# A change to a kernel

A Trainium2 kernel in raw Bass. Each change is traced through the code before it is run; then its result is given, and at the end why.

## The inputs

From the reference program:

~~~python
kernel_name = 'mk_conv_seq_d1_conv_nchw512_r2_243efe'
_drawn_inputs = setup_inputs
def setup_inputs(seed: int=0):
    np.random.seed(seed)
    _w = jnp.asarray
    def _rec_inputs():
        import jax
        import jax.numpy as jnp
        _gk = jax.random.key(seed)
        x = -9.26e-05 + 0.9999 * jax.random.normal(jax.random.fold_in(_gk, 1), (32, 256, 48, 48), jnp.float32)
        return x
    x = _rec_inputs()
    def _L0_conv_setup():
        import jax, jax.numpy as jnp
        import numpy as np
        G = 32
        EPS = 1e-05
        N_ITER = 10
        def isqrt_newton_schulz(A, num_iters):
            B, dim, _ = A.shape
            normA = jnp.linalg.norm(A.reshape(B, -1), axis=1)[:, None, None]
            Y = A / normA
            I = jnp.eye(dim, dtype=A.dtype)[None]
            Z = jnp.broadcast_to(I, A.shape)
            for _ in range(num_iters):
                T = 0.5 * (3.0 * I - Z @ Y)
                Y = Y @ T
                Z = T @ Z
            return Z / jnp.sqrt(normA)
        key = jax.random.key(seed)
        kx, kw, kb = jax.random.split(key, 3)
        x = jax.random.normal(kx, (32, 256, 48, 48), dtype=jnp.float32)
        weight1 = jnp.eye(G, dtype=jnp.float32)[None] + 0.01 * jax.random.normal(kw, (1, G, G), dtype=jnp.float32)
        bias1 = 0.01 * jax.random.normal(kb, (1, G, 1), dtype=jnp.float32)
        return {'x': x, 'weight1': weight1, 'bias1': bias1}
    _L0_conv_all = _L0_conv_setup()
    _L0_conv_in = {k: v for k, v in _L0_conv_all.items() if k in ('weight1', 'bias1')}
    del _L0_conv_all
    return {'x': x, 'L0_conv_weight1': _L0_conv_in['weight1'], 'L0_conv_bias1': _L0_conv_in['bias1']}
def setup_inputs(seed=0):
    import zlib
    import numpy as np
    out = dict(_drawn_inputs(seed))
    spreads = {}
    factors = {'L0_conv_bias1': 5.583}
    for name, (base, spread) in spreads.items():
        noise = np.random.default_rng([zlib.crc32(name.encode()), seed]).standard_normal(out[name].shape)
        drawn = base * np.exp(spread * noise) if base else spread * noise
        out[name] = jnp.asarray(drawn.astype(out[name].dtype))
    for name, factor in factors.items():
        out[name] = (out[name] * factor).astype(out[name].dtype)
    return out
~~~

## The kernel

This version passes the check below. Lines that stand in the diff are not repeated here, as marked.

~~~python
from contextlib import ExitStack
import concourse.bass as bass
from concourse import mybir
FP32 = mybir.dt.float32
FP32R = mybir.dt.float32r
ALU = mybir.AluOpType
ACT = mybir.ActivationFunctionType
AX = mybir.AxisListType
IMAGES, CHANNELS, PIXELS = 32, 256, 48 * 48
G = 32
P = 128
BLOCKS = P // G
HALVES = CHANNELS // P
# ... lines 14 to 36 stand in the diff
    x_v = x.rearrange("n (h p) a b -> n p h (a b)", h=HALVES)
    out_v = out.rearrange("n (h p) a b -> n p h (a b)", h=HALVES)
    ctx = ExitStack()
    with ctx:
        def sb(name, shape, dt=FP32):
            return ctx.enter_context(nc.sbuf_tensor(name, shape, dt))
        def pb(name, shape):
            return ctx.enter_context(nc.psum_tensor(name, shape, FP32))
        def sem(name):
            return ctx.enter_context(nc.semaphore(name))
        xs = [sb(f"image{i}", [P, HALVES, PIXELS]) for i in range(SLOTS)]
        xt = [sb(f"transposed{i}", [P, PIECE]) for i in range(PIECES)]
        parts = [sb(f"parts{i}", [P, 2, PIECE], FP32R) for i in range(IMAGE_PIECES)]
        junk = sb("junk", [P, SHIFT_PIXELS], mybir.dt.bfloat16)
        eye = sb("eye", [P, P])
        eye_col = sb("eye_col", [P, G])
# ... lines 53 to 81 stand in the diff
        y_ps = pb("y_ps", [P, 2, 2 * BANK])
        chain_ps = pb("chain_ps", [P, BANK])
        shift_ps = pb("shift_ps", [P, BANK])
        consts_in = sem("consts_in")
        loaded = [sem(f"loaded{i}") for i in range(SLOTS)]
        stored = [[sem(f"stored{i}_{h}") for h in range(HALVES)] for i in range(SLOTS)]
        eye_ready = sem("eye_ready")
        setup_pool = sem("setup_pool")
        setup_dve = sem("setup_dve")
        consts_ready = sem("consts_ready")
        summed = sem("summed")
        shift_ready = sem("shift_ready")
        shift_copied = sem("shift_copied")
        centred = sem("centred")
        transposed = sem("transposed")
        high_ready = sem("high_ready")
        low_dve = sem("low_dve")
        low_pool = sem("low_pool")
        cov_done = sem("cov_done")
        cov_read = sem("cov_read")
        stats_ready = sem("stats_ready")
        chain_pe = sem("chain_pe")
        chain_dve = sem("chain_dve")
        chain_act = sem("chain_act")
# ... lines 106 to 127 stand in the diff
                sp.dma_start(w_nat[G * b:G * (b + 1), :], weight[0]).then_inc(consts_in, 16)
                sp.dma_start(b_col[G * b:G * (b + 1), :], bias[0]).then_inc(consts_in, 16)
# ... lines 130 to 136 stand in the diff
                        sp.dma_start(xs[n][:, h, :], x_v[bass.ds(SLOTS * r + SLOTS + n, 1), :, h, :].rearrange("o p s -> p (o s)")).then_inc(loaded[n], 16)
        @block.gpsimd
        def _(pool):
            nc.gpsimd.memset(eye[:], 0.0).then_inc(setup_pool, 1)
            pool.wait_ge(setup_pool, 1)
            nc.gpsimd.affine_select(out=eye[:], in_=eye[:], compare_op=ALU.not_equal, fill=1.0, base=0,
                                    pattern=[[-1, P]], channel_multiplier=1).then_inc(eye_ready, 1)
            def low_parts(n):
                for c in range(IMAGE_PIECES):
                    if c % PIECES < POOL_PIECES:
                        pool.wait_ge(high_ready, IMAGE_PIECES * n + c + 1)
                        nc.gpsimd.tensor_tensor(parts[c][:, 1, :], xt[c % PIECES][:], parts[c][:, 0, :].bitcast(FP32),
                                                ALU.subtract).then_inc(low_pool, 1)
            with pool.Fori(0, IMAGES) as n:
# ... lines 151 to 208 stand in the diff
                    act.wait_ge(stored[n][h], 16 * (IMAGES // SLOTS))
        @block.vector
        def _(dve):
            done = [0]
            def then(ins):
                done[0] += 1
# ... lines 215 to 234 stand in the diff
                     + [low_pool] * POOL_PIECES + [low_dve] * (PIECES - POOL_PIECES))
# ... lines 236 to 274 stand in the diff
                    def link(ins):
                        at[0] += 1
# ... lines 277 to 283 stand in the diff
                                                            op0=ALU.mult, op1=ALU.subtract))
                        link(nc.vector.scalar_tensor_tensor(out=cov[:], in0=neg_cov[:], scalar=-1.0, in1=eps_eye[:],
                                                            op0=ALU.mult, op1=ALU.add))
# ... lines 287 to 293 stand in the diff
                                                            op0=ALU.mult, op1=ALU.add))
# ... lines 295 to 360 stand in the diff
                        nc.tensor.matmul(sums, crossed, mean_col[:], start=False, stop=True)
                        nc.tensor.matmul(chain_ps[rows, C_COV + G:C_COV + G + HALVES], mean_col[:], rests, start=True, stop=True)
                        for h in range(HALVES):
                            ins = nc.tensor.matmul(chain_ps[rows, C_OUTER:C_OUTER + G],
                                                   rests[:, h:h + 1].to_broadcast([P, G]), mean_col[:],
                                                   start=h == 0, stop=h == HALVES - 1)
# ... lines 367 to 442 stand in the diff
    import concourse.bacc as bacc
    from concourse.bass_utils import run_bass_kernel_spmd
    nc = bacc.Bacc("TRN2", target_bir_lowering=False, num_devices=1)
    arrays = {"x": np.ascontiguousarray(x), "weight1": np.ascontiguousarray(L0_conv_weight1),
              "bias1": np.ascontiguousarray(L0_conv_bias1)}
    ins = [nc.dram_tensor(name, a.shape, mybir.dt.from_np(a.dtype), kind="ExternalInput").ap()
           for name, a in arrays.items()]
    out = nc.dram_tensor("y", arrays["x"].shape, FP32, kind="ExternalOutput").ap()
    whiten(nc, *ins, out)
    return run_bass_kernel_spmd(nc, [arrays], core_ids=[0]).results[0]["y"]
~~~

## The check

Each version is built for the chip and then run in the instruction-level simulator with its race detector on. The run must end, and the outputs must be finite and agree with the reference within bounds. A version can fail by a data race, a semaphore race, a deadlock, NaN or inf, wrong values, a read of memory that it has not written, or a refusal by the build. The simulator fills memory that was never written with NaN and refuses most reads of bytes that still belong to an earlier tile.

## Change 1, to the kernel above

~~~diff
--- before.py
+++ after.py
@@ -14,23 +14,25 @@
 SAMPLES = CHANNELS // G * PIXELS
 EPS = 1e-5
 NEWTON = 10
-BATCH = BLOCKS
-BATCHES = IMAGES // BATCH
-SLOTS = 2 * BATCH
+PAIR = 2
+PAIRS = IMAGES // PAIR
+SLOTS = 8
+PERIOD = SLOTS // PAIR
+Q = PAIR * G
 SHIFT_PIXELS = PIXELS // 2
 PIECES = 3
 PIECE = PIXELS // PIECES
 IMAGE_PIECES = HALVES * PIECES
 PIECE_BLOCKS = PIECE // P
 POOL_PIECES = 2
-SHIFT_AT = 3 * PIECE_BLOCKS
+SHIFT_AT = 2
 BANK = 512
 GATHER, NORM, FIRST_NEWTON = 0, 1, 2
 FOLD, SPREAD, OFFSET = FIRST_NEWTON + 2 * NEWTON, FIRST_NEWTON + 2 * NEWTON + 1, FIRST_NEWTON + 2 * NEWTON + 2
 PE_STEPS = OFFSET + 1
 DVE_OPS = [5, 8] + [1, 1] * NEWTON + [5, 2, 1]
 DVE_TOTAL = sum(DVE_OPS)
-C_COV, C_OUTER, C_NORM, C_PRODUCT, C_NEXT, C_SPREAD, C_OFFSET = 0, G + HALVES, 2 * G + HALVES, 0, 2 * P, 0, 2 * P
+C_COV, C_OUTER, C_NORM, C_PRODUCT, C_NEXT, C_SPREAD, C_OFFSET = 0, G + HALVES, 2 * G + HALVES, 0, 2 * Q, 0, 2 * Q
 def dve_after(step):
     return sum(DVE_OPS[:step + 1])
 def whiten(nc, x, weight, bias, out):
@@ -53,29 +55,30 @@
         mean_col = sb("mean_col", [P, G])
         shift_mat = sb("shift_mat", [P, P])
         blocks = sb("blocks", [P, BLOCKS, G])
-        pick = sb("pick", [P, BATCH, BLOCKS, G])
-        eps_eye = sb("eps_eye", [P, G])
-        eye15 = sb("eye15", [P, 2, P])
+        pick = sb("pick", [Q, PAIR, BLOCKS, G])
+        eps_eye = sb("eps_eye", [Q, G])
+        eye15 = sb("eye15", [Q, 2, Q])
         w_nat = sb("w_nat", [P, G])
         w_t = sb("w_t", [P, G])
         b_col = sb("b_col", [P, 1])
         shift_sum = sb("shift_sum", [P, 2])
         shift = sb("shift", [P, 2])
         masked = sb("masked", [P, 2, BLOCKS, G])
-        stats = sb("stats", [P, 2, BATCH, 2 * G + HALVES])
-        gathered = sb("gathered", [P, C_NORM])
-        d_col = sb("d_col", [P, 1])
-        neg_cov = sb("neg_cov", [P, G])
-        cov = sb("cov", [P, G])
-        cov_sq = sb("cov_sq", [P, G])
-        col = sb("col", [P, 12])
-        y_start = sb("y_start", [P, 1, G])
-        yz = sb("yz", [P, 2, P])
-        tu = sb("tu", [P, 2, P])
-        folded = sb("folded", [P, G + 1])
-        apply_w = sb("apply_w", [P, BATCH, BLOCKS, G])
-        d_rep = sb("d_rep", [P, BATCH])
-        y_bias = sb("y_bias", [P, BATCH])
+        stats = sb("stats", [P, 2, PAIR, 2 * G + HALVES])
+        gathered = sb("gathered", [Q, C_NORM])
+        d_col = sb("d_col", [Q, 1])
+        neg_cov = sb("neg_cov", [Q, G])
+        cov = sb("cov", [Q, G])
+        cov_sq = sb("cov_sq", [Q, G])
+        col_all = sb("col", [P, 11])
+        yz_all = sb("yz", [P, 2, Q])
+        tu_all = sb("tu", [P, 2, Q])
+        col, yz, tu = col_all[0:Q, :], yz_all[0:Q], tu_all[0:Q]
+        y_start = sb("y_start", [Q, 1, G])
+        folded = sb("folded", [Q, G + 1])
+        apply_w = sb("apply_w", [P, 2, PAIR, BLOCKS, G])
+        d_rep = sb("d_rep", [P, PAIR])
+        y_bias = sb("y_bias", [P, 2, PAIR])
         credits = sb("credits", [P, 16])
         ROW, N2, ROOT, RECIP, TWICE, HALF_RN, RN, ROOT2, RECIP2, TWICE2, RSQ = (col[:, i:i + 1] for i in range(11))
         cov_ps = pb("cov_ps", [P, 2, BANK])
@@ -106,22 +109,28 @@
         y_done = sem("y_done")
         y_read = sem("y_read")
         block = ctx.enter_context(nc.Block())
-        def phases(eng, phase):
-            phase(0, None, 0, 0, None)
-            with eng.Fori(0, BATCHES // 2 - 1) as r:
-                phase(2 * r + 1, 2 * r, 1, r, r)
-                phase(2 * r + 2, 2 * r + 1, 0, r + 1, r)
-            last = BATCHES // 2 - 1
-            phase(BATCHES - 1, BATCHES - 2, 1, last, last)
-            phase(None, BATCHES - 1, 0, None, last)
+        def exists(r, c):
+            return not isinstance(r, int) or 0 <= c < PAIRS
+        def image(r, c, i):
+            return PAIR * PERIOD * r + PAIR * c + i
+        def slot_of(c, i):
+            return PAIR * (c % PERIOD) + i
+        def later(c, i, d):
+            return c + (i + d) // PAIR, (i + d) % PAIR
         def wait_low(eng, half, o, ahead):
             if o < POOL_PIECES:
                 eng.wait_ge(low_pool, POOL_PIECES * (half + ahead) + o + 1)
             else:
                 eng.wait_ge(low_dve, (PIECES - POOL_PIECES) * (half + ahead) + o - POOL_PIECES + 1)
-        def later(k, i, d):
-            k, i = k + (i + d) // BATCH, (i + d) % BATCH
-            return (k, i) if not isinstance(k, int) or k < BATCHES else None
+        def phases(eng, phase):
+            steady = (PAIRS - 4) // PERIOD
+            for c in range(2):
+                phase(0, c)
+            with eng.Fori(0, steady) as r:
+                for c in range(2, 2 + PERIOD):
+                    phase(r, c)
+            for c in range(2 + PERIOD * steady, PAIRS + 2):
+                phase(0, c)
         @block.sync
         def _(sp):
             for b in range(BLOCKS):
@@ -130,7 +139,7 @@
             for n in range(SLOTS):
                 for h in range(HALVES):
                     sp.dma_start(xs[n][:, h, :], x_v[n, :, h, :]).then_inc(loaded[n], 16)
-            with sp.Fori(0, BATCHES // 2 - 1) as r:
+            with sp.Fori(0, IMAGES // SLOTS - 1) as r:
                 for n in range(SLOTS):
                     for h in range(HALVES):
                         sp.wait_ge(stored[n][h], 16 * r + 16)
@@ -151,58 +160,59 @@
                 low_parts(n)
         @block.scalar
         def _(act):
-            def centre(k, use, parity, i):
-                n = BATCH * k + i
-                slot = xs[BATCH * parity + i]
-                act.wait_ge(loaded[BATCH * parity + i], 32 * use + 32)
-                nc.scalar.activation(junk[:], slot[:, 0, 0:SHIFT_PIXELS], ACT.Identity,
-                                     accum_out=shift_sum[:, i % 2:i % 2 + 1]).then_inc(summed, 1)
-                act.wait_ge(shift_ready, n + 1)
-                nc.scalar.copy(shift[:, i % 2:i % 2 + 1], shift_ps[:, 0:1]).then_inc(shift_copied, 1)
-                act.wait_ge(shift_copied, n + 1 + 1)
+            def sum_shift(r, c, i):
+                n = image(r, c, i)
+                act.wait_ge(loaded[slot_of(c, i)], 32 * (r + c // PERIOD) + 32)
+                nc.scalar.activation(junk[:], xs[slot_of(c, i)][:, 0, 0:SHIFT_PIXELS], ACT.Identity,
+                                     accum_out=shift_sum[:, i:i + 1]).then_inc(summed, 1)
+            def centre(r, c, i, h):
+                n = image(r, c, i)
+                if h == 0:
+                    act.wait_ge(shift_ready, n + 1)
+                    nc.scalar.copy(shift[:, i:i + 1], shift_ps[:, 0:1]).then_inc(shift_copied, 1)
+                    act.wait_ge(shift_copied, n + 1 + 1)
+                slot = xs[slot_of(c, i)]
+                nc.scalar.activation(slot[:, h, :], slot[:, h, :], ACT.Identity, bias=shift[:, i:i + 1],
+                                     accum_out=stats[:, c % 2, i, 2 * G + h:2 * G + h + 1]).then_inc(centred, 1)
+            def output(r, c, i, q):
+                m = IMAGE_PIECES * image(r, c, i) + q
+                h, o = q // PIECES, q % PIECES * PIECE
+                if i == 0 and q == 0:
+                    act.wait_ge(chain_dve, DVE_TOTAL * (PERIOD * r + c) + DVE_TOTAL)
+                act.wait_ge(y_done, m + 1)
+                slot = xs[slot_of(c, i)]
+                nc.scalar.activation(slot[:, h, o:o + PIECE], y_ps[:, q % 2, 0:PIECE], ACT.Identity,
+                                     bias=y_bias[:, c % 2, i:i + 1]).then_inc(y_read, 1)
+                if q % PIECES == PIECES - 1:
+                    act.wait_ge(y_read, m + 1 + 2)
+                    n = image(r, c, i)
+                    dst = out_v[n, :, h, :] if isinstance(n, int) else out_v[bass.ds(n, 1), :, h, :].rearrange("o p s -> p (o s)")
+                    act.dma_start(dst, slot[:, h, :]).then_inc(stored[slot_of(c, i)][h], 16)
+            def roots(r, c):
+                s = PERIOD * r + c
+                act.wait_ge(chain_dve, DVE_TOTAL * s + dve_after(GATHER) + 1)
+                nc.scalar.activation(ROOT, N2, ACT.Sqrt).then_inc(chain_act, 1)
+                act.wait_ge(chain_dve, DVE_TOTAL * s + dve_after(GATHER) + 5)
+                nc.scalar.activation(ROOT2, RN, ACT.Sqrt).then_inc(chain_act, 1)
+            def phase(r, c):
+                for i in range(PAIR):
+                    ahead = later(c, i, 2)
+                    for q in range(IMAGE_PIECES):
+                        if exists(r, c - 2):
+                            output(r, c - 2, i, q)
+                        if q == 0 and i == 0 and exists(r, c - 1):
+                            roots(r, c - 1)
+                        if exists(r, ahead[0]):
+                            if q == 0:
+                                sum_shift(r, *ahead)
+                            elif q == SHIFT_AT:
+                                centre(r, *ahead, 0)
+                            elif q == SHIFT_AT + 2:
+                                centre(r, *ahead, 1)
+            for i in range(PAIR):
+                sum_shift(0, 0, i)
                 for h in range(HALVES):
-                    ins = nc.scalar.activation(slot[:, h, :], slot[:, h, :], ACT.Identity,
-                                               bias=shift[:, i % 2:i % 2 + 1],
-                                               accum_out=stats[:, parity, i, 2 * G + h:2 * G + h + 1])
-                    ins.then_inc(centred, 1)
-            def output(s, parity, i):
-                n = BATCH * s + i
-                slot = xs[BATCH * parity + i]
-                for c in range(IMAGE_PIECES):
-                    h, o = c // PIECES, c % PIECES * PIECE
-                    if i == 0 and c == 0:
-                        act.wait_ge(chain_dve, DVE_TOTAL * s + DVE_TOTAL)
-                    act.wait_ge(y_done, IMAGE_PIECES * n + c + 1)
-                    nc.scalar.activation(slot[:, h, o:o + PIECE], y_ps[:, c % 2, 0:PIECE], ACT.Identity,
-                                         bias=y_bias[:, i:i + 1]).then_inc(y_read, 1)
-                    if c % PIECES == PIECES - 1:
-                        act.wait_ge(y_read, IMAGE_PIECES * n + c + 1 + 2)
-                        act.dma_start(out_at(n, h), slot[:, h, :]).then_inc(stored[BATCH * parity + i][h], 16)
-            def out_at(n, h):
-                if isinstance(n, int):
-                    return out_v[n, :, h, :]
-                return out_v[bass.ds(n, 1), :, h, :].rearrange("o p s -> p (o s)")
-            def phase(k, s, parity, k_use, s_use):
-                if s is not None:
-                    act.wait_ge(chain_dve, DVE_TOTAL * s + dve_after(GATHER) + 1)
-                    nc.scalar.activation(ROOT, N2, ACT.Sqrt).then_inc(chain_act, 1)
-                    act.wait_ge(chain_dve, DVE_TOTAL * s + dve_after(GATHER) + 5)
-                    nc.scalar.activation(ROOT2, RN, ACT.Sqrt).then_inc(chain_act, 1)
-                for i in range(BATCH):
-                    if i >= 2 and s is not None:
-                        output(s, 1 - parity, i - 2)
-                        if i == 3:
-                            output(s, 1 - parity, 2)
-                    following = None if k is None else later(k, i, 2)
-                    if following:
-                        if i < BATCH - 2:
-                            centre(k, k_use, parity, i + 2)
-                        else:
-                            centre(k + 1, k_use + parity, 1 - parity, i + 2 - BATCH)
-                if s is not None:
-                    output(s, 1 - parity, 3)
-            centre(0, 0, 0, 0)
-            centre(0, 0, 0, 1)
+                    centre(0, 0, i, h)
             phases(act, phase)
             for n in range(SLOTS):
                 for h in range(HALVES):
@@ -215,20 +225,21 @@
                 ins.then_inc(setup_dve, 1)
                 dve.wait_ge(setup_dve, done[0])
             dve.wait_ge(eye_ready, 1)
-            then(nc.vector.memset(blocks[:], 0.0))
+            for padded in (col_all, yz_all, tu_all, blocks):
+                then(nc.vector.memset(padded[:], 0.0))
             for b in range(BLOCKS):
                 rows = slice(G * b, G * (b + 1))
                 then(nc.vector.memset(blocks[rows, b, :], 1.0))
                 then(nc.vector.tensor_copy(eye_col[rows, :], eye[rows, rows]))
             then(nc.vector.tensor_scalar(mean_col[:], eye_col[:], 1.0 / SAMPLES, None, ALU.mult))
-            then(nc.vector.tensor_scalar(eps_eye[:], eye_col[:], EPS, None, ALU.mult))
+            then(nc.vector.tensor_scalar(eps_eye[:], eye_col[0:Q, :], EPS, None, ALU.mult))
             for b in range(BLOCKS):
                 then(nc.vector.tensor_scalar(shift_mat[:, G * b:G * (b + 1)], eye_col[:],
                                              -1.0 / (BLOCKS * SHIFT_PIXELS), None, ALU.mult))
-                for i in range(BATCH):
-                    then(nc.vector.tensor_copy(pick[:, i, b, :], eye[:, G * i:G * (i + 1)]))
+                for i in range(PAIR):
+                    then(nc.vector.tensor_copy(pick[:, i, b, :], eye[0:Q, G * i:G * (i + 1)]))
             for m in range(2):
-                then(nc.vector.tensor_scalar(eye15[:, m, :], eye[:], 1.5, None, ALU.mult))
+                then(nc.vector.tensor_scalar(eye15[:, m, :], eye[0:Q, 0:Q], 1.5, None, ALU.mult))
             dve.wait_ge(consts_in, 16 * 2 * BLOCKS)
             then(nc.vector.transpose(w_t[:], w_nat[:]))
             ahead = ([shift_copied, stats_ready] + [cov_read, y_read] * 2 + [cov_done] * IMAGE_PIECES
@@ -236,39 +247,39 @@
             for i, free in enumerate(ahead):
                 nc.vector.memset(credits[:, i:i + 1], 0.0).then_inc(free, 1)
             nc.vector.memset(credits[:, len(ahead):len(ahead) + 1], 0.0).then_inc(consts_ready, 1)
-            def transpose(k, parity, i, c):
-                m = IMAGE_PIECES * (BATCH * k + i) + c
-                h, o = c // PIECES, c % PIECES
-                half = HALVES * (BATCH * k + i) + h
+            def transpose(r, c, i, q):
+                h, o = q // PIECES, q % PIECES
+                half = HALVES * image(r, c, i) + h
                 if o == 0:
                     dve.wait_ge(centred, half + 1)
                 wait_low(dve, half, o, 0)
-                nc.vector.transpose(xt[o][:], xs[BATCH * parity + i][:, h, PIECE * o:PIECE * (o + 1)]).then_inc(transposed, 1)
-            def split(k, i, c):
-                m = IMAGE_PIECES * (BATCH * k + i) + c
-                o = c % PIECES
+                nc.vector.transpose(xt[o][:], xs[slot_of(c, i)][:, h, PIECE * o:PIECE * (o + 1)]).then_inc(transposed, 1)
+            def split(r, c, i, q):
+                m = IMAGE_PIECES * image(r, c, i) + q
+                o = q % PIECES
                 dve.wait_ge(transposed, m + 1)
                 dve.wait_ge(cov_done, m + 1)
-                nc.vector.tensor_copy(parts[c][:, 0, :], xt[o][:]).then_inc(high_ready, 1)
+                nc.vector.tensor_copy(parts[q][:, 0, :], xt[o][:]).then_inc(high_ready, 1)
                 if o >= POOL_PIECES:
                     dve.wait_ge(high_ready, m + 1)
-                    nc.vector.tensor_tensor(parts[c][:, 1, :], xt[o][:], parts[c][:, 0, :].bitcast(FP32),
+                    nc.vector.tensor_tensor(parts[q][:, 1, :], xt[o][:], parts[q][:, 0, :].bitcast(FP32),
                                             ALU.subtract).then_inc(low_dve, 1)
-            def covariance_out(k, parity, i):
-                n = BATCH * k + i
+            def covariance_out(r, c, i):
+                n = image(r, c, i)
                 dve.wait_ge(cov_done, IMAGE_PIECES * (n + 1) + IMAGE_PIECES)
                 dve.wait_ge(stats_ready, n + 1)
-                nc.vector.tensor_tensor(masked[:], cov_ps[:, i % 2, 0:2 * P].rearrange("p (m b g) -> p m b g", m=2, b=BLOCKS),
+                nc.vector.tensor_tensor(masked[:], cov_ps[:, i, 0:2 * P].rearrange("p (m b g) -> p m b g", m=2, b=BLOCKS),
                                         blocks[:].unsqueeze(1).to_broadcast([P, 2, BLOCKS, G]), ALU.mult).then_inc(cov_read, 1)
                 dve.wait_ge(cov_read, n + 1 + 2)
-                nc.vector.tensor_reduce(stats[:, parity, i, 0:2 * G].rearrange("p (m g) -> p m g", m=2),
+                nc.vector.tensor_reduce(stats[:, c % 2, i, 0:2 * G].rearrange("p (m g) -> p m g", m=2),
                                         masked[:].rearrange("p m b g -> p m g b"),
                                         AX.X, ALU.add).then_inc(stats_ready, 1)
-            def diagonal(dst, src, n):
+            def diagonal(dst, src, n, rows, count):
                 return nc.vector.tensor_tensor(
-                    dst, src.unsqueeze(2).to_broadcast([P, n, BLOCKS, G]),
-                    blocks[:].unsqueeze(1).to_broadcast([P, n, BLOCKS, G]), ALU.mult)
-            def chain(s, first, last):
+                    dst, src.unsqueeze(2).to_broadcast([rows, n, count, G]),
+                    blocks[0:rows, 0:count, :].unsqueeze(1).to_broadcast([rows, n, count, G]), ALU.mult)
+            def chain(r, c, first, last):
+                s = PERIOD * r + c
                 for t in range(first, last):
                     at = [dve_after(t - 1) if t else 0]
                     dve.wait_ge(chain_pe, PE_STEPS * s + t + 1)
@@ -277,7 +288,7 @@
                         ins.then_inc(chain_dve, 1)
                         dve.wait_ge(chain_dve, DVE_TOTAL * s + at[0])
                     if t == GATHER:
-                        link(nc.vector.tensor_copy(gathered[:], chain_ps[:, 0:C_NORM]))
+                        link(nc.vector.tensor_copy(gathered[:], chain_ps[0:Q, 0:C_NORM]))
                         link(nc.vector.tensor_tensor(d_col[:], gathered[:, G:G + 1], gathered[:, G + 1:G + 2], ALU.add))
                         link(nc.vector.scalar_tensor_tensor(out=neg_cov[:], in0=gathered[:, C_OUTER:C_OUTER + G],
                                                             scalar=d_col[:, 0:1], in1=gathered[:, 0:G],
@@ -287,7 +298,7 @@
                         link(nc.vector.scalar_tensor_tensor(out=cov_sq[:], in0=cov[:], scalar=1.0, in1=cov[:],
                                                             op0=ALU.mult, op1=ALU.mult, accum_out=ROW))
                     elif t == NORM:
-                        link(nc.vector.tensor_copy(N2, chain_ps[:, C_NORM:C_NORM + 1]))
+                        link(nc.vector.tensor_copy(N2, chain_ps[0:Q, C_NORM:C_NORM + 1]))
                         dve.wait_ge(chain_act, 2 * s + 1)
                         link(nc.vector.reciprocal(RECIP, ROOT))
                         link(nc.vector.scalar_tensor_tensor(out=TWICE, in0=N2, scalar=RECIP, in1=ROOT,
@@ -295,66 +306,68 @@
                         link(nc.vector.reciprocal(HALF_RN, TWICE))
                         link(nc.vector.tensor_scalar(RN, HALF_RN, 2.0, None, ALU.mult))
                         link(nc.vector.tensor_scalar(y_start[:, 0, :], cov[:], RN, None, ALU.mult))
-                        link(diagonal(yz[:, 0:1, :].rearrange("p m (b g) -> p m b g", b=BLOCKS), y_start[:], 1))
-                        link(nc.vector.tensor_copy(yz[:, 1, :], eye[:]))
+                        link(diagonal(yz[:, 0:1, :].rearrange("p m (b g) -> p m b g", b=PAIR), y_start[:], 1, Q, PAIR))
+                        link(nc.vector.tensor_copy(yz[:, 1, :], eye[0:Q, 0:Q]))
                     elif t < FOLD and (t - FIRST_NEWTON) % 2 == 0:
                         link(nc.vector.scalar_tensor_tensor(
-                            out=tu[:], in0=chain_ps[:, C_PRODUCT:C_PRODUCT + 2 * P].rearrange("p (m g) -> p m g", m=2),
+                            out=tu, in0=chain_ps[0:Q, C_PRODUCT:C_PRODUCT + 2 * Q].rearrange("p (m g) -> p m g", m=2),
                             scalar=-0.5, in1=eye15[:], op0=ALU.mult, op1=ALU.add))
                     elif t < FOLD:
-                        link(nc.vector.tensor_copy(yz[:], chain_ps[:, C_NEXT:C_NEXT + 2 * P].rearrange("p (m g) -> p m g", m=2)))
+                        link(nc.vector.tensor_copy(yz, chain_ps[0:Q, C_NEXT:C_NEXT + 2 * Q].rearrange("p (m g) -> p m g", m=2)))
                     elif t == FOLD:
                         dve.wait_ge(chain_act, 2 * s + 2)
                         link(nc.vector.reciprocal(RECIP2, ROOT2))
                         link(nc.vector.scalar_tensor_tensor(out=TWICE2, in0=RN, scalar=RECIP2, in1=ROOT2,
                                                             op0=ALU.mult, op1=ALU.add))
                         link(nc.vector.tensor_scalar(RSQ, TWICE2, 0.5, None, ALU.mult))
-                        link(nc.vector.tensor_scalar(folded[:, 0:G], chain_ps[:, C_PRODUCT:C_PRODUCT + G], RSQ, None, ALU.mult))
+                        link(nc.vector.tensor_scalar(folded[:, 0:G], chain_ps[0:Q, C_PRODUCT:C_PRODUCT + G], RSQ, None, ALU.mult))
                         link(nc.vector.tensor_copy(folded[:, G:G + 1], d_col[:]))
                     elif t == SPREAD:
-                        dve.wait_ge(y_read, BATCH * IMAGE_PIECES * s + 2)
-                        new = chain_ps[:, C_SPREAD:C_SPREAD + BATCH * (G + 1)].rearrange("p (i g) -> p i g", i=BATCH)
-                        link(diagonal(apply_w[:], new[:, :, 0:G], BATCH))
+                        if exists(r, c - 2):
+                            dve.wait_ge(y_read, IMAGE_PIECES * image(r, c - 1, 0) + 2)
+                        new = chain_ps[:, C_SPREAD:C_SPREAD + PAIR * (G + 1)].rearrange("p (i g) -> p i g", i=PAIR)
+                        link(diagonal(apply_w[:, c % 2], new[:, :, 0:G], PAIR, P, BLOCKS))
                         link(nc.vector.tensor_copy(d_rep[:].unsqueeze(2), new[:, :, G:G + 1]))
                     else:
-                        link(nc.vector.tensor_scalar(y_bias[:], chain_ps[:, C_OFFSET:C_OFFSET + BATCH], -1.0,
+                        link(nc.vector.tensor_scalar(y_bias[:, c % 2, :], chain_ps[:, C_OFFSET:C_OFFSET + PAIR], -1.0,
                                                      b_col[:, 0:1], ALU.mult, ALU.add))
-            def phase(k, s, parity, k_use, s_use):
-                for i in range(BATCH):
-                    chained = i < 2 and s is not None
-                    following = None if k is None else later(k, i, 1)
-                    for c in range(IMAGE_PIECES):
-                        step = 2 * (IMAGE_PIECES * i + c)
+            def phase(r, c):
+                for i in range(PAIR):
+                    following = later(c, i, 1)
+                    chained, splits = exists(r, c - 1), exists(r, following[0])
+                    for q in range(IMAGE_PIECES):
+                        step = 2 * (IMAGE_PIECES * i + q)
                         if chained:
-                            chain(s, step, step + 1)
-                        if following:
-                            transpose(following[0], parity if i < BATCH - 1 else 1 - parity, following[1], c)
+                            chain(r, c - 1, step, step + 1)
+                        if splits:
+                            transpose(r, *following, q)
                         if chained:
-                            chain(s, step + 1, step + 2)
-                        if following:
-                            split(following[0], following[1], c)
-                    if k is not None:
-                        covariance_out(k, parity, i)
-                    if i == 1 and s is not None:
-                        chain(s, 4 * IMAGE_PIECES, PE_STEPS)
-            for c in range(IMAGE_PIECES):
-                transpose(0, 0, 0, c)
-                split(0, 0, c)
+                            chain(r, c - 1, step + 1, step + 2)
+                        if splits:
+                            split(r, *following, q)
+                    if exists(r, c):
+                        covariance_out(r, c, i)
+                if chained:
+                    chain(r, c - 1, 2 * PAIR * IMAGE_PIECES, PE_STEPS)
+            for q in range(IMAGE_PIECES):
+                transpose(0, 0, 0, q)
+                split(0, 0, 0, q)
             phases(dve, phase)
         @block.tensor
         def _(pe):
-            def shift_of(k, i):
-                n = BATCH * k + i
+            def shift_of(r, c, i):
+                n = image(r, c, i)
                 pe.wait_ge(summed, n + 1)
                 pe.wait_ge(shift_copied, n + 1)
-                nc.tensor.matmul(shift_ps[:, 0:1], shift_mat[:], shift_sum[:, i % 2:i % 2 + 1],
+                nc.tensor.matmul(shift_ps[:, 0:1], shift_mat[:], shift_sum[:, i:i + 1],
                                  start=True, stop=True).then_inc(shift_ready, 1)
-            def chain(s, parity, t):
+            def chain(r, c, t):
+                s = PERIOD * r + c
                 if t == GATHER:
-                    pe.wait_ge(stats_ready, BATCH * s + BATCH + 1)
-                    for i in range(BATCH):
+                    pe.wait_ge(stats_ready, PAIR * s + PAIR + 1)
+                    for i in range(PAIR):
                         rows = slice(G * i, G * (i + 1))
-                        squares, crossed, rests = (stats[:, parity, i, G * m:min(G * (m + 1), 2 * G + HALVES)] for m in range(3))
+                        squares, crossed, rests = (stats[:, c % 2, i, G * m:min(G * (m + 1), 2 * G + HALVES)] for m in range(3))
                         sums = chain_ps[rows, C_COV:C_COV + G]
                         nc.tensor.matmul(sums, mean_col[:], squares, start=True, stop=False)
                         nc.tensor.matmul(sums, mean_col[:], crossed, start=False, stop=False)
@@ -367,76 +380,70 @@
                     ins.then_inc(chain_pe, 1)
                     return
                 pe.wait_ge(chain_dve, DVE_TOTAL * s + dve_after(t - 1))
-                y_d, z_d = yz[:, 0, :], yz[:, 1, :]
+                y_d, z_d = yz_all[:, 0, :], yz_all[:, 1, :]
                 if t == NORM:
-                    ins = nc.tensor.matmul(chain_ps[:, C_NORM:C_NORM + 1], blocks[:].rearrange("p b g -> p (b g)"),
-                                           ROW, start=True, stop=True)
+                    ins = nc.tensor.matmul(chain_ps[0:Q, C_NORM:C_NORM + 1], blocks[:, 0:PAIR, :].rearrange("p b g -> p (b g)"),
+                                           col_all[:, 0:1], start=True, stop=True)
                 elif t < FOLD and (t - FIRST_NEWTON) % 2 == 0:
-                    nc.tensor.matmul(chain_ps[:, C_PRODUCT:C_PRODUCT + P], z_d, y_d, start=True, stop=True)
-                    ins = nc.tensor.matmul(chain_ps[:, C_PRODUCT + P:C_PRODUCT + 2 * P], y_d, z_d, start=True, stop=True)
+                    nc.tensor.matmul(chain_ps[0:Q, C_PRODUCT:C_PRODUCT + Q], z_d, y_d, start=True, stop=True)
+                    ins = nc.tensor.matmul(chain_ps[0:Q, C_PRODUCT + Q:C_PRODUCT + 2 * Q], y_d, z_d, start=True, stop=True)
                 elif t < FOLD:
-                    nc.tensor.matmul(chain_ps[:, C_NEXT:C_NEXT + P], y_d, tu[:, 0, :], start=True, stop=True)
-                    ins = nc.tensor.matmul(chain_ps[:, C_NEXT + P:C_NEXT + 2 * P], z_d, tu[:, 1, :], start=True, stop=True)
+                    nc.tensor.matmul(chain_ps[0:Q, C_NEXT:C_NEXT + Q], y_d, tu_all[:, 0, :], start=True, stop=True)
+                    ins = nc.tensor.matmul(chain_ps[0:Q, C_NEXT + Q:C_NEXT + 2 * Q], z_d, tu_all[:, 1, :], start=True, stop=True)
                 elif t == FOLD:
-                    ins = nc.tensor.matmul(chain_ps[:, C_PRODUCT:C_PRODUCT + G], z_d, w_t[:], start=True, stop=True)
+                    ins = nc.tensor.matmul(chain_ps[0:Q, C_PRODUCT:C_PRODUCT + G], z_d, w_t[:], start=True, stop=True)
                 elif t == SPREAD:
-                    for i in range(BATCH):
+                    for i in range(PAIR):
                         at = C_SPREAD + (G + 1) * i
                         ins = nc.tensor.matmul(chain_ps[:, at:at + G + 1], pick[:, i, :, :].rearrange("p b g -> p (b g)"),
                                                folded[:], start=True, stop=True)
                 else:
-                    for i in range(BATCH):
+                    for i in range(PAIR):
                         ins = nc.tensor.matmul(chain_ps[:, C_OFFSET + i:C_OFFSET + i + 1],
-                                               apply_w[:, i, :, :].rearrange("p b g -> p (b g)"), d_rep[:, i:i + 1],
+                                               apply_w[:, c % 2, i, :, :].rearrange("p b g -> p (b g)"), d_rep[:, i:i + 1],
                                                start=True, stop=True)
                 ins.then_inc(chain_pe, 1)
-            def covariance(k, i, s, parity, shift_image):
-                if k is not None:
-                    n = BATCH * k + i
+            def covariance(r, c, i, q):
+                n = image(r, c, i)
+                if q == 0:
                     pe.wait_ge(cov_read, n + 1)
-                for b in range(IMAGE_PIECES * PIECE_BLOCKS):
-                    c, o = b // PIECE_BLOCKS, b % PIECE_BLOCKS * P
-                    if k is not None:
-                        if b % PIECE_BLOCKS == 0:
-                            wait_low(pe, HALVES * n + c // PIECES, c % PIECES, 1)
-                        high, low = (parts[c][:, m, o:o + P] for m in range(2))
-                        first, last = b == 0, b == IMAGE_PIECES * PIECE_BLOCKS - 1
-                        nc.tensor.matmul(cov_ps[:, i % 2, 0:2 * P], high, parts[c][:, :, o:o + P], start=first, stop=False)
-                        ins = nc.tensor.matmul(cov_ps[:, i % 2, 0:P], low, low, start=False, stop=last)
-                        if b % PIECE_BLOCKS == PIECE_BLOCKS - 1:
-                            ins.then_inc(cov_done, 1)
-                    if s is not None and i < 2 and b % 3 == 2:
-                        chain(s, 1 - parity, 12 * i + b // 3)
-                    if b == SHIFT_AT and shift_image is not None:
-                        shift_of(*shift_image)
-            def output(s, parity, i):
-                n = BATCH * s + i
-                if i == 0:
-                    pe.wait_ge(chain_dve, DVE_TOTAL * s + DVE_TOTAL)
-                w = apply_w[:, i, :, :].rearrange("p b g -> p (b g)")
-                for c in range(IMAGE_PIECES):
-                    pe.wait_ge(y_read, IMAGE_PIECES * n + c + 1)
-                    h, o = c // PIECES, c % PIECES * PIECE
-                    for a in range(0, PIECE, BANK):
-                        z = min(BANK, PIECE - a)
-                        ins = nc.tensor.matmul(y_ps[:, c % 2, a:a + z], w, xs[BATCH * parity + i][:, h, o + a:o + a + z],
-                                               start=True, stop=True)
-                    ins.then_inc(y_done, 1)
-            def phase(k, s, parity, k_use, s_use):
-                for i in range(BATCH):
-                    if i >= 2 and s is not None:
-                        output(s, 1 - parity, i - 2)
-                        if i == 3:
-                            output(s, 1 - parity, 2)
-                    covariance(k, i, s, parity, None if k is None else later(k, i, 2))
-                    if i == 1 and s is not None:
-                        for t in range(24, PE_STEPS):
-                            chain(s, 1 - parity, t)
-                if s is not None:
-                    output(s, 1 - parity, 3)
+                wait_low(pe, HALVES * n + q // PIECES, q % PIECES, 1)
+                for b in range(PIECE_BLOCKS):
+                    high, low = (parts[q][:, m, P * b:P * (b + 1)] for m in range(2))
+                    first, last = q == 0 and b == 0, q == IMAGE_PIECES - 1 and b == PIECE_BLOCKS - 1
+                    nc.tensor.matmul(cov_ps[:, i, 0:2 * P], high, parts[q][:, :, P * b:P * (b + 1)], start=first, stop=False)
+                    ins = nc.tensor.matmul(cov_ps[:, i, 0:P], low, low, start=False, stop=last)
+                ins.then_inc(cov_done, 1)
+            def output(r, c, i, q):
+                if i == 0 and q == 0:
+                    pe.wait_ge(chain_dve, DVE_TOTAL * (PERIOD * r + c) + DVE_TOTAL)
+                pe.wait_ge(y_read, IMAGE_PIECES * image(r, c, i) + q + 1)
+                h, o = q // PIECES, q % PIECES * PIECE
+                for a in range(0, PIECE, BANK):
+                    z = min(BANK, PIECE - a)
+                    ins = nc.tensor.matmul(y_ps[:, q % 2, a:a + z], apply_w[:, c % 2, i, :, :].rearrange("p b g -> p (b g)"),
+                                           xs[slot_of(c, i)][:, h, o + a:o + a + z], start=True, stop=True)
+                ins.then_inc(y_done, 1)
+            def phase(r, c):
+                for i in range(PAIR):
+                    ahead = later(c, i, 2)
+                    for q in range(IMAGE_PIECES):
+                        step = 2 * (IMAGE_PIECES * i + q)
+                        if exists(r, c):
+                            covariance(r, c, i, q)
+                        if exists(r, c - 1):
+                            chain(r, c - 1, step)
+                        if q == SHIFT_AT and exists(r, ahead[0]):
+                            shift_of(r, *ahead)
+                        if exists(r, c - 2):
+                            output(r, c - 2, i, q)
+                        if exists(r, c - 1):
+                            chain(r, c - 1, step + 1)
+                if exists(r, c - 1):
+                    chain(r, c - 1, PE_STEPS - 1)
             pe.wait_ge(consts_ready, 1)
-            shift_of(0, 0)
-            shift_of(0, 1)
+            for i in range(PAIR):
+                shift_of(0, 0, i)
             phases(pe, phase)
 def kernel(x, L0_conv_weight1, L0_conv_bias1):
     import numpy as np
~~~

### Trace

1. The hunks, in order.
- Constants: `BATCH` 4 becomes `PAIR` 2; `PAIRS` 16, `SLOTS` 8, `PERIOD` 4, `Q` 64, `SHIFT_AT` 2, `C_NEXT` = `C_OFFSET` = 128.
- Buffers: the chain tiles shrink to 64 partitions; `col_all`, `yz_all`, `tu_all` keep 128; `apply_w` and `y_bias` gain a parity axis.
- Helpers `exists`, `image`, `slot_of`, `later`; `phases` runs c = 0..17.
- SP: reload loop bound `IMAGES // SLOTS - 1`.
- ACT: `sum_shift`, `centre`, `output`, `roots` interleaved per piece (`summed`, `shift_ready`, `shift_copied`, `centred`, `y_done`, `y_read`, `chain_act`, `stored`).
- DVE setup: memsets of the padded tiles, 64-row constants.
- DVE: `transpose`, `split`, `covariance_out`, `chain` re-indexed; the SPREAD wait changes.
- PE: chain operands, `covariance` and `output` per piece, new `phase`.

2. Loop structure. `steady` = 12 // 4 = 3. Phases 0 and 1 are static, the loop gives 4r+c = 2..13, and the tail runs 14..17. Inside the loop c−2 ≥ 0 and c+1 ≤ 6, so every pair exists. The SP bound is 3, as the old `BATCHES // 2 - 1`. `slot_of` equals image mod 8. The `loaded` wait for pair 4 (r=0, c=4) is 32·1+32 = 64, the second load. For r=2, c=6 (pair 14) it is 32·3+32 = 128, the fourth. The counts agree.

3. Does the PE prologue block? It issues `shift_of(0,0,0)` and `shift_of(0,0,1)`. The first waits `summed` ≥ 1 and `shift_copied` ≥ 1 (the credit). ACT sums image 0, waits `shift_ready` ≥ 1, copies (`shift_copied` = 2), centres, then sums image 1. The second needs `summed` ≥ 2 and `shift_copied` ≥ 2, and both arrive.

4. Is there a cycle inside steady phase p, image i? Per q, PE issues covariance(p,i,q), chain step 2(6i+q), `shift_of` at q=2, output(p−2), and the next chain step.
- i=0, q=0: covariance needs the low part of image 2p, made by GpSimd after DVE's `split` in phase p−1, i=1. GATHER needs `stats_ready` ≥ 2s+3 with s = p−1, which both `covariance_out` calls of phase p−1 plus the credit supply.
- output(p−2,0,0) needs `chain_dve` ≥ 41(p−2)+41, the chain that ended in phase p−1.
- DVE at NORM waits `chain_act` ≥ 2s+1. ACT reaches `roots` after output q=0, whose `y_done` PE issues before NORM. `roots` waits for 41s+6 (N2 copied), then 41s+10 (RN written). ACT is held only until DVE's fifth NORM link.
- DVE's `transpose` of following = (p,1) waits `centred` ≥ 2n+h+1. Image (p,1) was centred in phase p−1, i=1. At i=1 the image (p+1,0) was centred during i=0 of this phase.
- `split` waits `cov_done` ≥ m+1 with 6 credits, that is covariance of the previous image, same q, which PE issues first in that q.
- ACT's `centre` at q=2 waits `shift_ready`. It follows output q=2, and PE issues `shift_of` before that output. `shift_of` needs the q=0 sum, already issued.
- PE covariance(p,1,0) waits `cov_read` ≥ n+1 with 2 credits, image n−2, read in phase p−1.
No wait points forward in another engine's stream.

5. Does the reload block `sum_shift`? In phase p it needs the slot of pair p+1, last held by pair p−3. That pair's stores were issued by ACT in phase p−1, so SP's `stored` waits are met without anything later.

6. SPREAD's wait and the parity buffers. `y_read` ≥ 6·image(c−1,0)+2 means all outputs of pairs up to c−2 were read by ACT. Those follow PE's matmuls through `y_done`. `apply_w[:, c % 2]` and `y_bias[:, c % 2]` were last read by pair c−2, so the overwrite is ordered. Chain c runs in phase c+1, and pair c−2 was output in phase c, so the count is reachable. In the loop with r=0, c=1 (from phase c=2), `exists` is true and the wait is `y_read` ≥ 2, the credits. With r=1, c=1, pair 5 waits 6·8+2 = 50, outputs through pair 3.

7. `stats[:, c % 2, i, 64+h]`: ACT writes pair p+1 in phase p, and PE's GATHER of pair p−1 reads the same parity at the start of phase p. Is that ordered? `centre(...,0)` at q=2 follows `act.wait_ge(shift_ready, n + 1)`. `shift_of` is issued on PE after GATHER, and the Trainium skill, page "TensorE: Matmul & The Clock Gate", states that matmuls start and end in program order. In phase 1 the same wait holds. DVE's `covariance_out` writes parity p % 2, read by GATHER of p−2, which DVE has already waited on through `chain_pe`.

8. `shift_sum[:, i]` and `shift[:, i]`. The sum for image n+2 overwrites what `shift_of(n)` read, and ACT waited `shift_ready` ≥ n+1 in `centre`. The copy into `shift[:, i]` for n+2 follows ACT's own bias reads for n. Waits on `shift_copied` of image n+1 order the h=0 read. The h=1 read of n precedes the copy for n+1, and ACT waits for that copy to complete, so it is covered the same way. In the prologue, image 0's h=1 precedes image 1's copy. For image 1, its h=1 read precedes image 2's copy, waited on before image 3's.

9. `junk` is written by consecutive sums with waits on later ACT instructions between them. The in-place centre of half 0 follows the sum through `summed` and `shift_ready`. ACT's output write into `slot` follows `y_done` of the PE read of that piece; DVE's transposes of it lie before the chain.

10. `y_ps[:, q % 2]`: PE waits `y_read` ≥ m+1 with 2 credits, piece m−2, same buffer since 6 is even. 768 columns split as 512 + 256, one bank each. The store waits m+3, its own last piece.

11. Shapes and first writes. The padded rows 64..127 of `col_all`, `yz_all`, `tu_all` are zeroed in setup, with `then` waits, before `consts_ready`. The Newton matmuls have K=128, M=64, N=64 into `chain_ps[0:Q]`. NORM reads only column 0 of `col_all`, with `blocks[:, 0:2]` giving M=64. FOLD gives z·`w_t` with zero rows contributing nothing. SPREAD has K=64 from partition 0, M=128, columns 0..65; OFFSET writes columns 128..129 on 128 partitions. `diagonal` for `yz` uses `blocks[0:64, 0:2]`, both inputs in partition 0. `pick[p,i,b,g]` = eye[p, 32i+g] selects image i. All these are written before the first read.

12. Is PSUM accumulation disturbed? `cov_ps[:, i]` keeps one open group per bank, while chain, shift and y use other banks. Every chain group closes within its step. DVE's `chain_ps` reads alternate with PE writes through `chain_pe` and `chain_dve`. GATHER has no `chain_dve` wait: does it overwrite before DVE's OFFSET read of the previous chain? DVE issues that read, and waits on its link, after `covariance_out(p−1,1)`, so `stats_ready` does not cover it. The columns differ (0..65 against 128..129), but the bank and quadrants are shared. The Trainium skill, page "PSUM — Partial Sum Buffer", states that two engines on one bank and quadrant collide even at disjoint columns.

13. Following step 12. PE ends phase p−1 with OFFSET of pair p−2, then issues covariance(p,0,0) and GATHER(p−1). Covariance(p,0,0) waits only on low parts split before DVE's last `covariance_out`. The wait `chain_dve` ≥ 41(p−2)+41 sits in output(p−2,0,0), which comes after GATHER. So nothing orders GATHER's write on partitions 0..63 against DVE's `tensor_scalar` read of `chain_ps[:, 128:130]`. Formerly the whole chain ended at i=1, before DVE's later `covariance_out` calls, and `stats_ready` covered it. The pair first occurs at phase 2.

14. Weighing. No deadlock, unwritten read or illegal operand shows in the printed lines. The unordered PE write and DVE read in the `chain_ps` bank at the start of phase 2 stands on every schedule. The bytes are disjoint, so detection rests on the bank rule. The forecast is a data race by PSUM bank conflict.

Verdict before the run: it fails with a data race (chance of passing: 33 in 100).

### Result

The version failed with a data race.

~~~text
PsumBankConflict: PSUM bank conflict (core 0): PE WRITE(chain_ps) and the earlier DVE READ(chain_ps) both use PSUM bank 6, partitions 0-31, and nothing orders them: the earlier instruction is DVE instruction #164 and engine PE is only synchronized with DVE instructions through #163.
Prior Instruction I-1329 : DVE TensorScalarPtr wait:S[chain_pe]>=25 out=[dt.float32@y_bias_set:[[4, 128], [1, 2]]] in=[dt.float32@chain_ps_set+128:[[512, 128], [1, 2]], -1, dt.float32@b_col_set:[[1, 128], [1, 1]]] op0=AluOpType.mult reverse0=False op1=AluOpType.add reverse1=False apply_transpose=False is_tensor_scalar_addr=False is_scalar_tensor_tensor=False is_tensor_tensor_scan=False negate_second_output=False  update:S[chain_dve]++1
Current Instruction I-3898 :  PE Matmult wait:S[stats_ready]>=R[PE_tmp_3895] out=[dt.float32@chain_ps_set:[[512, 32], [1, 32]]] in=[dt.float32@stats_set+132:[[264, 128], [1, 32]], dt.float32@mean_col_set:[[32, 128], [1, 32]]] start_tensor_calc=True stop_tensor_calc=False tile_size=(128, 32) tile_position=(0, 0) 
~~~

## Trying a fix

Step 13 found this fault. The PE WRITE is GATHER's `start=True` matmul on partitions 0-31; the DVE READ is the `y_bias` instruction #164, while PE is synchronized only through #163. GATHER must wait for the previous chain's last `chain_dve` count, `DVE_TOTAL * s`.

~~~diff
--- before.py
+++ after.py
@@ -366,4 +366,6 @@
                 if t == GATHER:
                     pe.wait_ge(stats_ready, PAIR * s + PAIR + 1)
+                    if exists(r, c - 1):
+                        pe.wait_ge(chain_dve, DVE_TOTAL * s)
                     for i in range(PAIR):
                         rows = slice(G * i, G * (i + 1))
~~~

Count 41·s includes the OFFSET read of chain s−1, so every GATHER follows the last DVE access to the bank. The guard leaves out only the first chain. No cycle arises: PE has already issued that OFFSET and the covariances which DVE needs before it. The remaining risk is a second unordered pair hidden by this early stop, in the loop or the tail; the other waits were recounted and appear sufficient, so a pass is likely. Chance of passing: 88 in 100.

The patched version passed the check.

The run confirms that the added `chain_dve` wait orders GATHER after the previous chain's OFFSET read and deadlocks nowhere in the simulator; the patched version was not run on a chip. The patch cures the fault. It gives up only the overlap of GATHER with the previous chain's tail on DVE, which was the conflict itself, and keeps the rest of the change. Later chain steps already wait on `chain_dve`, so the printed code shows no other place to mend.

## Why change 1 failed

The rule comes from the Trainium skill, page "PSUM — Partial Sum Buffer": two engines that access one bank and quadrant at the same time collide even at disjoint columns. Before the change, two more `covariance_out` calls followed the chain's end, and GATHER awaited their increments; PE's `output`, with its `chain_dve` wait, also came first. On a chip an overlap raises `PSUM_COLLISION` and can corrupt `y_bias`; no chip run shows whether the two accesses overlap in time.

The trace in hindsight. Steps 12 and 13 decided it: the bank, the instruction pair and phase 2 match the message. The doubt in step 14, whether disjoint columns are flagged, is settled: they are. Step 13 is false in "waits only on low parts": at q = 0 `covariance` also waits on `cov_read`, but that count is raised in the previous phase's first `covariance_out`, before the OFFSET read, so the conclusion stands. Step 12's alternation claim holds only within one chain, as its next sentences say. The trace named no second fault, and the patched version showed none.

To carry over. When a rescheduling moves the last step of a PE–DVE chain behind the increment that the next chain's first matmul waits on, check which wait now orders that matmul after the last DVE read of the same PSUM bank and quadrant, whatever the columns.
